# A change to a kernel

A Trainium2 kernel in raw Bass. Each change is traced through the code before it is run; then its result is given, and at the end why.

## The inputs

From the reference program:

~~~python
kernel_name = 'mk_hybrid_d2_jaxref_r8_0025a0'
~~~

The reference program's inputs, by name, type and shape:

~~~text
L0_attn_a_x: float32 [4, 512, 128]
L0_attn_a_Wq: float32 [128, 128]
L0_attn_a_bq: float32 [128]
L0_attn_a_Wk: float32 [128, 128]
L0_attn_a_bk: float32 [128]
L0_attn_a_Wv: float32 [128, 128]
L0_attn_a_bv: float32 [128]
L0_attn_a_Wo: float32 [128, 128]
L0_attn_a_bo: float32 [128]
L0_attn_b_w_cq: float32 [128, 96]
L0_attn_b_g_qnorm: float32 [96]
L0_attn_b_w_dq_nope: float32 [96, 512]
L0_attn_b_w_dq_rope: float32 [96, 1024]
L0_attn_b_w_ckv: float32 [128, 32]
L0_attn_b_g_kvnorm: float32 [32]
L0_attn_b_w_dk_nope: float32 [32, 512]
L0_attn_b_w_dv: float32 [32, 512]
L0_attn_b_w_krope: float32 [128, 64]
L0_attn_b_w_imp: float32 [128, 1]
L0_attn_b_w_selk: float32 [128, 1536]
L0_attn_b_w_selv: float32 [128, 512]
L0_attn_b_w_wink: float32 [128, 1536]
L0_attn_b_w_winv: float32 [128, 512]
L0_attn_b_w_gate: float32 [128, 3]
L0_attn_b_w_proj: float32 [512, 128]
L0_ffn_n1_w: float32 [128]
L0_ffn_n2_w: float32 [128]
L0_ffn_wq: float32 [128, 128]
L0_ffn_wk: float32 [128, 128]
L0_ffn_wv: float32 [128, 128]
L0_ffn_wo: float32 [128, 128]
L0_ffn_qn_w: float32 [8]
L0_ffn_kn_w: float32 [8]
L0_ffn_gate_w: float32 [4, 128]
L0_ffn_e0_up: float32 [256, 128]
L0_ffn_e0_down: float32 [128, 256]
L0_ffn_e1_w1: float32 [256, 128]
L0_ffn_e1_w2: float32 [256, 128]
L0_ffn_e1_down: float32 [128, 256]
L0_ffn_e2_l1: float32 [256, 128]
L0_ffn_e2_l2: float32 [256, 256]
L0_ffn_e2_l3: float32 [256, 256]
L0_ffn_e2_l4: float32 [128, 256]
L0_ffn_e3_down: float32 [128, 128]
L0_ffn_e3_up: float32 [256, 128]
L0_ffn_e3_out: float32 [128, 256]
L1_attn_a_Wq: float32 [128, 128]
L1_attn_a_bq: float32 [128]
L1_attn_a_Wk: float32 [128, 128]
L1_attn_a_bk: float32 [128]
L1_attn_a_Wv: float32 [128, 128]
L1_attn_a_bv: float32 [128]
L1_attn_a_Wbeta: float32 [128, 128]
L1_attn_a_bbeta: float32 [128]
L1_attn_a_Walpha: float32 [128, 128]
L1_attn_a_balpha: float32 [128]
L1_attn_b_w_qkv: float32 [128, 3072]
L1_attn_b_w_gates: float32 [128, 16]
L1_attn_b_w_out: float32 [1024, 128]
L1_ffn_weight: float32 [128, 128]
L1_ffn_bias: float32 [128]
~~~

## The kernel

This version passes the check below. Parts that the changes do not touch are left out, as marked.

~~~python
from contextlib import ExitStack
import numpy as np
import concourse.bass as bass
from concourse import mybir
F32 = mybir.dt.float32
BF16 = mybir.dt.bfloat16
ALU = mybir.AluOpType
ACT = mybir.ActivationFunctionType
AX = mybir.AxisListType
P = 128
BATCH, SEQ, D = 4, 512, 128
NT = SEQ // P
NG = 4
# ... lines 14 to 37 left out
    at, out = 0, {}
# ... lines 39 to 249 left out
def score_max(pe, m, q, k, bank_of, before, done):
    for i in range(NT):
# ... lines 252 to 255 left out
        pe.matmul(bank[:, i * P:(i + 1) * P], m.identb[:], m.mask_qk[:], start=False, stop=True,
                  skip_group_check=True).then_inc(done, 1)
def score_unit(pe, m, q, k, u, bank, done):
    for n, (kt, at) in enumerate(UNITS[u]):
# ... lines 260 to 263 left out
    mm.then_inc(done, 1)
# ... lines 265 to 272 left out
def take_swapped(dve, to, bank, done):
    dve.tensor_copy(to[0:64, :], bank[64:P, :])
    dve.tensor_copy(to[64:P, :], bank[0:64, :]).then_inc(done, 1)
# ... lines 276 to 300 left out
def ffn_attention(nc, m):
# ... lines 302 to 308 left out
    with ExitStack() as ctx:
# ... lines 310 to 312 left out
        with nc.Block() as block:
            @block.tensor
            def _(pe):
# ... lines 316 to 332 left out
                def turn_maxes(g):
                    pe.wait_ge(s["maxed"], 16 * (g + 1))
                    if g:
                        pe.wait_ge(s["augmented"], g)
                    else:
                        pe.wait_ge(s["laid"], 2 * NG)
                    for t in range(NT):
                        mm = pe.transpose(m.ps[7][:, t * P:(t + 1) * P], m.NM[:, g % 2, t, :], m.ident)
                    mm.then_inc(s["max_turned"], 1)
# ... lines 342 to 360 left out
                turn_maxes(0)
                first(4)
                for n in range(17):
                    if n < 16:
                        second(n)
                    if n % 4 == 3 and n < 15:
                        turn_maxes(n // 4 + 1)
# ... lines 368 to 404 left out
            def _(dve):
# ... lines 406 to 431 left out
                def augment(g):
                    dve.wait_ge(s["q_small"], g + 1)
                    dve.wait_ge(s["max_turned"], g + 1)
                    dve.tensor_tensor(m.QTall[:, g, :], m.QTall[:, g, :], m.ps[7][:], ALU.add
                                      ).then_inc(s["augmented"], 1)
# ... lines 437 to 444 left out
                augment(0)
                largest(4)
                for n in range(17):
                    if n % 4 == 3 and n < 15:
                        augment(n // 4 + 1)
# ... lines 450 to 491 left out
def experts(nc, m):
    with ExitStack() as ctx:
# ... lines 494 to 496 left out
        with nc.Block() as block:
            @block.tensor
            def _(pe):
# ... lines 500 to 506 left out
                done = 0
                for n, (name, sources, w, at, func) in enumerate(HIDDEN):
                    if n >= 6:
                        pe.wait_ge(s["hidden"], n - 5)
                    for k, src in enumerate(sources or (None,)):
                        if src:
                            pe.wait_ge(s["hidden"], TILE[src] + 1)
                        rhs = m.hid[:, TILE[src], :] if src else m.YT[:]
# ... lines 515 to 517 left out
                    while outs and outs[0][0] == n:
# ... lines 519 to 522 left out
                        if done == 0:
                            pe.wait_ge(s["logits"], 1)
                        if done >= 2:
                            pe.wait_ge(s["mixed"], 4 * (done - 1))
                        for t in range(NT):
                            r = slice(t * P, (t + 1) * P)
                            pe.matmul(m.ps[6 + done % 2][:, r], m.hid[:, TILE[a], r], m.w[w][:, 0:P],
                                      start=(t == 0), stop=False, skip_group_check=True)
                            mm = pe.matmul(m.ps[6 + done % 2][:, r], m.hid[:, TILE[b], r],
# ... lines 532 to 534 left out
                        done += 1
# ... lines 536 to 615 left out
LATENT, SELECTED, WINDOW = 0, 1, 2
W_Q, W_WIN, W_SEL, W_LATENT = 0, 2, 4, 6
JOBS = [(g, x, j) for g in range(NG)
        for x, j in [(LATENT, j) for j in range(4)] + [(WINDOW, j) for j in range(4)] + [(SELECTED, 0)]]
PER_GROUP = 9
def preparations():
    order, upto = [("q", 0, j) for j in range(4)] + [JOBS[0], JOBS[1]], []
    for k in range(len(JOBS)):
        if k + 2 < len(JOBS):
            order.append(JOBS[k + 2])
# ... lines 626 to 630 left out
PREPS, PREPS_UPTO = preparations()
PREP_AT = {item: n for n, item in enumerate(PREPS)}
FIRST_PREPS = 6
JOB_UNITS = [1 if x == SELECTED else 3 for _, x, _ in JOBS]
UNITS_BEFORE = [sum(JOB_UNITS[:k]) for k in range(len(JOBS) + 1)]
MAXES = [1 if x == SELECTED else NT for _, x, _ in JOBS]
MAXES_BEFORE = [sum(MAXES[:k]) for k in range(len(JOBS) + 1)]
def ends_kind(k):
    g, x, j = JOBS[k]
    return x == SELECTED or j == 3
KINDS_BEFORE = [sum(ends_kind(i) for i in range(k)) for k in range(len(JOBS) + 1)]
def mla_prepare(nc, m):
    with ExitStack() as ctx:
# ... lines 644 to 646 left out
        with nc.Block() as block:
            @block.tensor
            def _(pe):
# ... lines 650 to 665 left out
                for t in range(NT):
                    mm = pe.matmul(m.ps[6][:, 0:3], m.ones[:], m.small[:, 4 * t:4 * t + 3],
# ... lines 668 to 674 left out
                pe.matmul(m.ps[6][:, 8:12], m.t["before"], m.small[:, 20:24], start=True, stop=False,
                          skip_group_check=True)
                for t in range(1, NT):
                    mm = pe.matmul(m.ps[6][:, 8 + t:12], m.ones[:], m.small[:, 20:24 - t],
# ... lines 679 to 686 left out
                for n in range(2 * NT):
# ... lines 688 to 692 left out
                    src = (m.YT if wide else m.NCT)[:, t * P:(t + 1) * P]
                    pe.matmul(m.ps[3 + n % 2][:], src, m.w["m_winv" if wide else "m_dv"],
# ... lines 695 to 699 left out
            def _(act):
# ... lines 701 to 703 left out
                for t in range(NT):
                    act.activation(m.B1[:, t, 0:96], m.ps[1][:, t * P:t * P + 96], ACT.Square,
                                   accum_out=m.small[:, 24 + t:25 + t]).then_inc(s["squares"], 1)
                    act.activation(m.B1[:, t, 96:P], m.ps[1][:, t * P + 96:(t + 1) * P], ACT.Square,
                                   accum_out=m.small[:, 28 + t:29 + t]).then_inc(s["squares"], 1)
                act.wait_ge(s["means"], 1)
                act.activation(m.small[:, 40:48], m.small[:, 32:40], ACT.Sqrt).then_inc(s["roots"], 1)
# ... lines 711 to 713 left out
                act.activation(m.small[:, 52:55], m.small[:, 48:51], ACT.Exp,
                               bias=m.small[:, 51:52]).then_inc(s["gexp"], 1)
# ... lines 716 to 725 left out
            def _(dve):
# ... lines 727 to 734 left out
                link(dve.tensor_scalar(m.small[:, 32:36], m.small[:, 24:28], 1.0 / 96, MLA_EPS,
                                       ALU.mult, ALU.add))
                dve.tensor_scalar(m.small[:, 36:40], m.small[:, 28:32], 1.0 / 32, MLA_EPS,
                                  ALU.mult, ALU.add).then_inc(s["means"], 1)
                dve.wait_ge(s["roots"], 1)
                link(dve.reciprocal(m.small[:, 56:64], m.small[:, 40:48]))
                for t in range(NT):
                    dve.tensor_scalar(m.H[:, t, 0:96], m.ps[1][:, t * P:t * P + 96],
                                      m.small[:, 56 + t:57 + t], None, ALU.mult).then_inc(s["normed"], 1)
                    dve.tensor_scalar(m.H[:, t, 96:P], m.ps[1][:, t * P + 96:(t + 1) * P],
                                      m.small[:, 60 + t:61 + t], None, ALU.mult).then_inc(s["normed"], 1)
                dve.wait_ge(s["gate_sum"], 1)
                dve.tensor_copy(m.small[:, 0:16].rearrange("p (t e) -> p t e", e=4)[:, :, 0:3],
# ... lines 748 to 750 left out
                link(dve.tensor_scalar(m.small[:, 48:51], m.ps[6][:, 0:3], 1.0 / SEQ, None, ALU.mult))
                dve.tensor_reduce(m.small[:, 51:52], m.small[:, 48:51], AX.X, ALU.max, negate=True
                                  ).then_inc(s["gmax"], 1)
                dve.wait_ge(s["gexp"], 1)
                link(dve.tensor_reduce(m.small[:, 55:56], m.small[:, 52:55], AX.X, ALU.add))
                link(dve.reciprocal(m.small[:, 16:17], m.small[:, 55:56]))
                dve.tensor_scalar(m.gates[:], m.small[:, 52:55], m.small[:, 16:17], None, ALU.mult
# ... lines 758 to 783 left out
                dve.tensor_scalar(m.small[:, 20:24], m.own[:, 12:16], KEEP - 0.5, None, ALU.is_lt
# ... lines 785 to 787 left out
                for t in range(NT):
                    dve.tensor_scalar(m.onehot[:, t, :].rearrange("p (r k) -> p r k", k=KEEP),
                                      m.t["iota"].unsqueeze(1).to_broadcast([P, 4, KEEP]),
                                      m.own[:, 16 + t:17 + t], m.small[:, 20 + t:21 + t],
                                      ALU.is_equal, ALU.mult).then_inc(s["onehot"], 1)
                dve.wait_ge(s["vs"], 1)
                dve.scalar_tensor_tensor(
                    m.VS, m.ps[0][:].rearrange("p (g n) -> p g n", g=NG), m.gates[:, 1:2],
                    m.t["block"][:, 0:P].unsqueeze(1).to_broadcast([P, NG, P]), ALU.mult, ALU.mult
                    ).then_inc(s["vs_read"], 1)
        clear(nc, used)
def mla_heads(nc, m, mw):
    scale = 96 ** -0.5
    with ExitStack() as ctx:
        s, used = sems(nc, ctx, "mla", "weights_even weights_odd prep plain roped added small max_scores maxed "
                       "max_turned augmented scores probs numden num_out den_out rden part normed out_sum residual")
        def landed(g):
            return (s["weights_even"], s["weights_odd"])[g % 2]
        def wt(g, part, j):
            at = 384 * part + 96 * j
            return m.mw[:, g % 2, at:at + 96]
        def q_tile(g, j):
            return m.Q[:, (g % 2) * 4 + j, :]
        def k_tile(k):
            _, x, j = JOBS[k]
            return (m.K1 if x == LATENT else m.KW)[0:97, j % 2, :]
        with nc.Block() as block:
            @block.sync
            def _(sp):
                for g in range(NG):
                    if g >= 2:
                        sp.wait_ge(s["prep"], PREP_AT[(g - 2, SELECTED, 0)] + 1)
                    sp.dma_start(m.mw[:, g % 2, :], mw[g]).then_inc(landed(g), 16)
            @block.tensor
            def _(pe):
                def prepare(p):
                    kind, a, b = PREPS[p]
                    g = a if kind == "q" else kind
                    pe.wait_ge(landed(g), 16 * (g // 2 + 1))
                    if p:
                        pe.wait_ge(s["roped"], p)
                    A, B = m.ps[6], m.ps[7]
                    if kind != "q" and a == LATENT:
                        mm = pe.matmul(A[0:96, :], wt(g, W_LATENT, b), m.NCT, start=True, stop=True)
                    elif kind != "q" and a == SELECTED:
                        for k, bank in enumerate((A, B)):
                            for j in range(4):
                                mm = pe.matmul(bank[0:96, KEEP * j:KEEP * j + KEEP], wt(g, W_SEL + k, j),
                                               m.SELT[:, 0:KEEP], start=True, stop=True)
                    else:
                        part, src, j = (W_Q, m.NCT, b) if kind == "q" else (W_WIN, m.YT[:], b)
                        for k, bank in enumerate((A, B)):
                            mm = pe.matmul(bank[0:96, :], wt(g, part + k, j), src, start=True,
                                           stop=True)
                    mm.then_inc(s["prep"], 1)
                def first(k):
                    g, x, j = JOBS[k]
                    pe.wait_ge(s["small"], PREP_AT[JOBS[k]] + 1)
                    if k:
                        pe.wait_ge(s["augmented"], MAXED_ROWS[k])
                    if x == SELECTED:
                        for t in range(NT):
                            for h in range(4):
                                c = t * P + KEEP * h
                                mm = pe.matmul(m.ps[0][:, c:c + KEEP],
                                               m.QB[0:96, 4 * (g % 2) + h, t * P:(t + 1) * P],
                                               m.KSB[0:96, KEEP * h:KEEP * h + KEEP],
                                               start=True, stop=True)
                        mm.then_inc(s["max_scores"], 1)
                    else:
                        def before(i):
                            if i >= 2:
                                pe.wait_ge(s["maxed"], MAXES_BEFORE[k] + i - 1)
                        score_max(pe, m, m.QB[0:96, 4 * (g % 2) + j, :],
                                  (m.K1B if x == LATENT else m.KWB)[0:96, j % 2, :],
                                  lambda i: i % 2, before, s["max_scores"])
                def turn_max(k, h):
                    for t in range(NT):
                        mm = pe.transpose(m.ps[0][:, t * P:(t + 1) * P], m.NMm[:, h, t, :], m.ident)
                    mm.then_inc(s["max_turned"], 1)
                def turn_maxes(k):
                    pe.wait_ge(s["maxed"], MAXES_BEFORE[k + 1])
                    for h in range(4 if JOBS[k][1] == SELECTED else 1):
                        if h:
                            pe.wait_ge(s["augmented"], MAXED_ROWS[k] + h)
                        turn_max(k, h)
# ... lines 874 to 879 stand in the diff
                            pe.wait_ge(s["probs"], n - 1)
                        if x == SELECTED:
                            for h in range(4):
                                mm = pe.matmul(m.ps[2 + n % 2][32 * h:32 * h + 32, :],
                                               m.KS[0:97, KEEP * h:KEEP * h + KEEP],
                                               q_tile(g, h)[0:97, :], start=True, stop=True)
                            mm.then_inc(s["scores"], 1)
                        else:
                            score_unit(pe, m, q_tile(g, j)[0:97, :], k_tile(k), u, m.ps[2 + n % 2],
                                       s["scores"])
                def values(k):
                    g, x, j = JOBS[k]
                    pe.wait_ge(s["probs"], UNITS_BEFORE[k + 1])
                    if (x == SELECTED or j == 0) and KINDS_BEFORE[k]:
                        pe.wait_ge(s["num_out"], KINDS_BEFORE[k])
                        pe.wait_ge(s["den_out"], KINDS_BEFORE[k])
                    if x == SELECTED:
                        pe.matmul(m.ps[4][:], m.VS[:, g, :], m.probs[:, k % 3, 0:SEQ], start=True,
                                  stop=True)
                        for to, at in ((0, 64), (64, 0)):
                            mm = pe.matmul(m.ps[5][to:to + 64, :], m.t["block"][:, at:at + 64],
                                           m.probs[:, k % 3, 0:SEQ], start=True, stop=True)
                    else:
                        v = m.V1 if x == LATENT else m.VW
                        mm = weigh_values(pe, m, m.probs[:, k % 3, :], lambda kt: v[:, kt, 4 * g + j, :],
                                          slice(32 * j, 32 * j + 32),
                                          slice(32 * ((j + 2) % 4), 32 * ((j + 2) % 4) + 32),
                                          m.ps[4], m.ps[5], m.ones[:, 0:32])
                    if ends_kind(k):
                        mm.then_inc(s["numden"], 1)
                for p in range(FIRST_PREPS):
                    prepare(p)
                first(0)
                turn_maxes(0)
                done = FIRST_PREPS
                for k in range(len(JOBS) + 1):
                    if k < len(JOBS):
# ... lines 917 to 926 stand in the diff
                            done += 1
                pe.wait_ge(s["normed"], 3 * NG)
                for g in range(NG):
                    for t in range(NT):
                        mm = pe.matmul(m.ps[0][:, t * P:(t + 1) * P], m.Aall[:, g, t * P:(t + 1) * P],
                                       m.w["m_proj"][:, g * P:(g + 1) * P], start=(g == 0 and t == 0),
                                       stop=(g == NG - 1), skip_group_check=True)
                mm.then_inc(s["out_sum"], 1)
            @block.scalar
            def _(act):
                def augment(k):
                    g, x, j = JOBS[k]
                    for h in range(4 if x == SELECTED else 1):
                        act.wait_ge(s["max_turned"], MAXED_ROWS[k] + h + 1)
                        act.copy(q_tile(g, h if x == SELECTED else j)[96:97, :], m.ps[0][96:97, :]
                                 ).then_inc(s["augmented"], 1)
                def take_num(k):
                    n = KINDS_BEFORE[k]
                    act.wait_ge(s["numden"], n + 1)
                    if n:
                        act.wait_ge(s["normed"], n)
                    act.copy(m.A[:], m.ps[4][:]).then_inc(s["num_out"], 1)
                augment(0)
                for k in range(len(JOBS)):
                    for u in range(JOB_UNITS[k]):
                        n = UNITS_BEFORE[k] + u
                        cols = SEQ if JOBS[k][1] == SELECTED else unit_cols(u)
                        act.wait_ge(s["scores"], n + 1)
# ... lines 955 to 964 stand in the diff
                def rope(p):
                    kind, a, b = PREPS[p]
                    dve.wait_ge(s["prep"], p + 1)
                    if kind != "q" and a == LATENT:
                        dve.tensor_copy(m.K1[64:96, b % 2, :], m.ps[6][64:96, :]).then_inc(s["roped"], 1)
                        return
                    n = SWAPS_BEFORE[p]
                    if kind != "q" and a == SELECTED:
                        heads = lambda x: x.rearrange("p (h k) -> p h k", k=KEEP)
                        A, B = heads(m.ps[6][0:96, 0:P]), heads(m.ps[7][0:96, 0:P])
                        C, S = (m.t[c][:, 0:KEEP].unsqueeze(1).to_broadcast([96, 4, KEEP])
                                for c in ("rope_c", "rope_s"))
                        to, tmp = heads(m.KS[0:96, :]), heads(m.R2[n % 2][0:96, 0:P])
                    else:
                        A, B, C, S = m.ps[6][0:96, :], m.ps[7][0:96, :], m.t["rope_c"], m.t["rope_s"]
                        to = q_tile(a, b)[0:96, :] if kind == "q" else m.KW[0:96, b % 2, :]
                        tmp = m.R2[n % 2][0:96, :]
                    dve.tensor_tensor(to, A, C, ALU.mult).then_inc(s["plain"], 1)
                    if n >= 2:
                        dve.wait_ge(s["added"], n - 1)
                    dve.tensor_tensor(tmp, B, S, ALU.mult).then_inc(s["roped"], 1)
                def largest(k):
                    g, x, j = JOBS[k]
                    if x == SELECTED:
                        dve.wait_ge(s["max_scores"], MAXES_BEFORE[k] + 1)
                        dve.tensor_reduce(m.NMm[:, :, :, 96:97].rearrange("p h t o -> p t (h o)"),
                                          m.ps[0][:].rearrange("p (t h k) -> p t h k", t=NT, h=4),
                                          AX.X, ALU.max, negate=True).then_inc(s["maxed"], 1)
                        return
                    for i in range(NT):
                        dve.wait_ge(s["max_scores"], MAXES_BEFORE[k] + i + 1)
                        dve.tensor_reduce(m.NMm[:, 0, i, 96:97], m.ps[i % 2][:, 0:(i + 1) * P], AX.X,
                                          ALU.max, negate=True).then_inc(s["maxed"], 1)
                def take_den(k):
                    n = KINDS_BEFORE[k]
                    dve.wait_ge(s["numden"], n + 1)
                    take_swapped(dve, m.R, m.ps[5], s["den_out"])
                def norm(k):
                    g, x, j = JOBS[k]
                    n = KINDS_BEFORE[k]
                    dve.wait_ge(s["den_out"], n + 1)
                    dve.reciprocal(m.R[:], m.R[:]).then_inc(s["rden"], 1)
                    dve.wait_ge(s["rden"], n + 1)
                    dve.wait_ge(s["num_out"], n + 1)
                    if x == LATENT:
                        dve.tensor_tensor(m.Aall[:, g, :], m.A[:], m.R[:], ALU.mult
                                          ).then_inc(s["normed"], 1)
                        return
                    dve.tensor_tensor(m.A[:], m.A[:], m.R[:], ALU.mult).then_inc(s["part"], 1)
                    dve.wait_ge(s["part"], n - g)
                    dve.wait_ge(s["normed"], n)
                    dve.tensor_tensor(m.Aall[:, g, :], m.Aall[:, g, :], m.A[:], ALU.add
                                      ).then_inc(s["normed"], 1)
                for p in range(FIRST_PREPS):
                    rope(p)
                largest(0)
                done = FIRST_PREPS
# ... lines 1022 to 1027 stand in the diff
                        rope(done)
                        done += 1
                    if k and ends_kind(k - 1):
                        norm(k - 1)
                take_den(len(JOBS) - 1)
                norm(len(JOBS) - 1)
                dve.wait_ge(s["out_sum"], 1)
                dve.tensor_tensor(flat(m.X), flat(m.X), m.ps[0][:], ALU.add).then_inc(s["residual"], 1)
            @block.gpsimd
            def _(pool):
                for p, (kind, a, b) in enumerate(PREPS):
                    pool.wait_ge(s["roped"], p + 1)
                    if p:
                        pool.wait_ge(s["small"], p)
                    if kind == "q":
                        to, src = m.QB[0:96, 4 * (a % 2) + b, :], q_tile(a, b)[0:96, :]
                    elif a == LATENT:
                        to, src = m.K1B[64:96, b % 2, :], m.K1[64:96, b % 2, :]
                    elif a == WINDOW:
                        to, src = m.KWB[0:96, b % 2, :], m.KW[0:96, b % 2, :]
                    else:
                        to, src = m.KSB[0:96, :], m.KS[0:96, :]
                    if kind == "q" or a != LATENT:
# ... lines 1051 to 1062 stand in the diff
    b.k, b.v, b.vbeta, b.vmean = (m.Q[:, 2 + n, :].rearrange("p (t c) -> p t c", t=NT) for n in range(4))
    b.logits, b.abs = m.B1, m.B2
    b.beta, b.logalpha = (m.PT[:, n, :].rearrange("p (t c) -> p t c", t=NT) for n in range(2))
    b.rep = m.hid[:, 0:2, :].rearrange("p n c -> p (n c)").rearrange("p (n c) -> p n c", n=8)
    b.decay, b.attn = m.hid[:, 2:4, :], m.hid[:, 4:6, :]
    b.state = m.PT[:, 2, 0:256].rearrange("p (c v) -> p c v", c=NT)
    scale = 64 ** -0.5
    with ExitStack() as ctx:
        s, used = sems(nc, ctx, "gla", LN_SEMS + "bcol heads heads_laid proj clipped copied absed exps logs "
                       "chain alpha_mean cum cum_laid curves rep decay_sum decay scores attn vbeta vmean "
                       "delta state intra_sum mem_sum residual")
        with nc.Block() as block:
            @block.tensor
            def _(pe):
                ln_tensor(pe, m, s, 0)
                pe.wait_ge(s["ln_yt"], 1)
                for t in range(NT):
                    pe.matmul(m.ps[3 + t][:], m.YT[:, t * P:(t + 1) * P], m.w["g_wkvab"],
                              start=True, stop=False)
                    pe.matmul(m.ps[3 + t][:], m.ones[0:1, 0:P], m.w["g_brow"], start=False, stop=True
                              ).then_inc(s["proj"], 1)
                for k in range(2):
                    pe.matmul(m.ps[1 + k][:], m.w["g_wqk"][:, k * P:(k + 1) * P], m.YT[:],
                              start=True, stop=True).then_inc(s["heads"], 1)
                pe.wait_ge(s["heads_laid"], 2)
                for h in range(2):
                    for c in range(NT):
                        r = slice(c * P, (c + 1) * P)
                        mm = pe.matmul(m.ps[1 + h][:, r], b.kT[64 * h:64 * h + 64, r],
                                       b.qT[64 * h:64 * h + 64, r], start=True, stop=True)
                    mm.then_inc(s["scores"], 1)
                pe.wait_ge(s["alpha_mean"], 1)
                pe.matmul(m.ps[7][:, 0:8], m.t["upto"], m.own[:, 0:8], start=True, stop=True)
                pe.matmul(m.ps[7][:, 8:16], m.ones[:], m.own[:, 0:8], start=True, stop=True
                          ).then_inc(s["cum"], 1)
                pe.wait_ge(s["rep"], 1)
                pe.wait_ge(s["copied"], 2 * NT)
                for h in range(2):
                    for c in range(NT):
                        r = slice(c * P, (c + 1) * P)
                        pe.matmul(m.ps[3 + h][:, r], b.rep[:, 2 * c + h, :], m.t["upto"],
                                  start=(c == 0), stop=False, skip_group_check=True)
                        mm = pe.matmul(m.ps[3 + h][:, r], m.identb[:], m.mask_kq[:], start=False,
                                       stop=True, skip_group_check=True)
                    mm.then_inc(s["decay_sum"], 1)
                pe.wait_ge(s["vmean"], 1)
                for c in range(NT - 1):
                    mm = pe.matmul(m.ps[5][:, c * P:(c + 1) * P], b.k[:, c, :], b.vmean[:, c, :],
                                   start=True, stop=True)
                mm.then_inc(s["delta"], 1)
                pe.wait_ge(s["vbeta"], 1)
                pe.wait_ge(s["attn"], 2)
                for c in range(NT):
                    for h in range(2):
                        mm = pe.matmul(m.ps[6][:, c * P + 64 * h:c * P + 64 * h + 64],
                                       b.attn[:, h, c * P:(c + 1) * P],
                                       b.vbeta[:, c, 64 * h:64 * h + 64], start=True, stop=True)
                mm.then_inc(s["intra_sum"], 1)
                for c in range(1, NT):
                    pe.wait_ge(s["state"], 2 * c)
                    for h in range(2):
                        q = slice(64 * h, 64 * h + 64)
                        mm = pe.matmul(m.ps[7 * h][:, c * P + 64 * h:c * P + 64 * h + 64],
                                       b.qT[q, c * P:(c + 1) * P], b.state[q, c, :],
                                       start=True, stop=True)
                mm.then_inc(s["mem_sum"], 1)
            @block.scalar
            def _(act):
                ln_scalar(act, m, s)
                ln_copy(act, m, s, 0)
                for t in range(NT):
                    act.wait_ge(s["clipped"], 2 * t + 2)
                    act.activation(b.k[:, t, :], m.ps[3 + t][:, 0:P], ACT.Copy, scale=scale
                                   ).then_inc(s["copied"], 1)
                    act.copy(b.v[:, t, :], m.ps[3 + t][:, P:256]).then_inc(s["copied"], 1)
                act.wait_ge(s["bcol"], 1)
                for k, to in enumerate((b.qT, b.kT)):
                    act.wait_ge(s["heads"], k + 1)
                    act.activation(to, m.ps[1 + k][:], ACT.Identity, scale=scale,
                                   bias=m.small[:, k:k + 1]).then_inc(s["heads_laid"], 1)
# ... lines 1143 to 1148 left out
                act.activation(m.small[:, 32:48], m.small[:, 16:32], ACT.Exp).then_inc(s["curves"], 1)
                for h in range(2):
                    act.wait_ge(s["decay_sum"], h + 1)
                    for c in range(NT):
                        n = 2 * c + h
                        act.activation(b.decay[:, h, c * P:(c + 1) * P],
                                       m.ps[3 + h][:, c * P:(c + 1) * P], ACT.Exp,
                                       bias=m.small[:, 48 + n:49 + n]).then_inc(s["decay"], 1)
            @block.vector
            def _(dve):
# ... lines 1159 to 1163 left out
                dve.tensor_scalar(m.small[:, 0:2], m.w["g_bcol"], scale, None, ALU.mult
# ... lines 1165 to 1185 left out
                link(dve.tensor_copy(m.small[:, 16:32], m.ps[7][:, 0:16]))
                dve.tensor_scalar(m.small[:, 48:56], m.small[:, 16:24], -1.0, None, ALU.mult
                                  ).then_inc(s["cum_laid"], 1)
                link(dve.tensor_reduce(sums(m.own[:, 8:16]), per_head(b.beta), AX.X, ALU.add))
                link(dve.tensor_scalar(m.small[:, 8:16], m.own[:, 8:16], 1.0 / 64, None, ALU.mult))
                dve.wait_ge(s["copied"], 2 * NT)
                dve.tensor_tensor(per_head(b.vmean), per_head(b.v),
                                  sums(m.small[:, 8:16]).unsqueeze(3).to_broadcast([P, NT, 2, 64]),
# ... lines 1194 to 1202 left out
                for c in range(NT - 1):
                    for h in range(2):
# ... lines 1205 to 1209 left out
                        else:
                            dve.wait_ge(s["state"], n - 1)
                            dve.scalar_tensor_tensor(b.state[q, c + 1, :], b.state[q, c, :],
                                                     m.small[q, 40 + n:41 + n], new, ALU.mult, ALU.add
# ... lines 1214 to 1217 left out
                for c in range(1, NT):
                    for h in range(2):
                        n, q = 2 * c + h, slice(64 * h, 64 * h + 64)
                        dve.scalar_tensor_tensor(m.X[:, c, q],
                                                 m.ps[7 * h][:, c * P + 64 * h:c * P + 64 * h + 64],
                                                 m.small[:, 32 + n:33 + n], m.X[:, c, q], ALU.mult,
# ... lines 1224 to 1226 left out
def quantize(dve, link, src, dst, tmp, scales, columns):
# ... lines 1228 to 1230 left out
    value, step, a, c = (t[:, 0:columns] for t in tmp)
    scale, inverse = scales[:, 0:n], scales[:, 16:16 + n]
    link(dve.tensor_reduce(scale, blocks(src), AX.X, ALU.max, apply_absolute_value=True))
    link(dve.tensor_scalar(scale, scale, 1.0 / 7.5, 1e-30, ALU.mult, ALU.max))
    link(dve.reciprocal(inverse, scale))
    link(dve.tensor_tensor(blocks(value), blocks(src), over(inverse), ALU.mult))
# ... lines 1237 to 1248 left out
def quantize_weight(nc, m):
    with ExitStack() as ctx:
        s, used = sems(nc, ctx, "qw", "chain ready turned laid")
        with nc.Block() as block:
            @block.vector
            def _(dve):
# ... lines 1255 to 1259 left out
                quantize(dve, link, m.w["q_w"], m.R[:, 0:P], [m.hid[:, n, :] for n in range(4)],
                         m.small, P).then_inc(s["ready"], 1)
# ... lines 1262 to 1270 left out
def quantized_linear(nc, m):
    with ExitStack() as ctx:
        s, used = sems(nc, ctx, "fp6", LN_SEMS + "chain ready turned laid out_sum residual")
        with nc.Block() as block:
            @block.vector
            def _(dve):
# ... lines 1277 to 1283 left out
                quantize(dve, link, flat(m.Y), flat(m.H), [m.hid[:, n, :] for n in range(4)], m.small,
# ... lines 1285 to 1480 left out
def more_memory(sb, m, b12):
# ... lines 1482 to 1489 left out
    m.S = m.probs[:, 0, 0:768].rearrange("p (g c n) -> p g c n", g=2, c=3)
# ... lines 1491 to 1510 left out
    m.small, m.own, m.gates = sb("small", [P, 64]), sb("own", [P, 20]), sb("gates", [P, 3])
# ... lines 1512 to 1588 left out
    at, cols = offsets(table)
# ... lines 1590 to 1620 left out
    one, zero = np.ones((32, SEQ), np.float32), np.zeros((32, SEQ), np.float32)
# ... lines 1622 to 1688 left out
~~~

## The check

Each version is built for the chip and then run in the instruction-level simulator with its race detector on. The run must end, and the outputs must be finite and agree with the reference within bounds. A version can fail by a data race, a semaphore race, a deadlock, NaN or inf, wrong values, a read of memory that it has not written, or a refusal by the build. The simulator fills memory that was never written with NaN and refuses most reads of bytes that still belong to an earlier tile.

## Change 1, to the kernel above

~~~diff
--- before.py
+++ after.py
@@ -874,6 +874,7 @@
                 def second(k):
                     g, x, j = JOBS[k]
                     pe.wait_ge(s["augmented"], MAXED_ROWS[k + 1])
+                    pe.wait_ge(s["added"], ADDED_FOR[k])
                     for u in range(JOB_UNITS[k]):
                         n = UNITS_BEFORE[k] + u
                         if n >= 2:
@@ -917,10 +918,13 @@
                         second(k)
                     if k + 1 < len(JOBS):
                         first(k + 1)
+                    if k + 2 < len(JOBS):
+                        prepare(done)
+                        done += 1
+                    if k + 1 < len(JOBS):
+                        turn_maxes(k + 1)
                     if k:
                         values(k - 1)
-                    if k + 1 < len(JOBS):
-                        turn_maxes(k + 1)
                     if k < len(JOBS):
                         while done < PREPS_UPTO[k]:
                             prepare(done)
@@ -955,10 +959,10 @@
                         act.activation(m.probs[:, k % 3, UNIT_AT[u]:UNIT_AT[u] + cols],
                                        m.ps[2 + n % 2][:, 0:cols], ACT.Exp, scale=scale
                                        ).then_inc(s["probs"], 1)
+                    if k + 1 < len(JOBS):
+                        augment(k + 1)
                     if k and ends_kind(k - 1):
                         take_num(k - 1)
-                    if k + 1 < len(JOBS):
-                        augment(k + 1)
                 take_num(len(JOBS) - 1)
             @block.vector
             def _(dve):
@@ -1022,6 +1026,9 @@
                 for k in range(len(JOBS)):
                     if k + 1 < len(JOBS):
                         largest(k + 1)
+                    if k + 2 < len(JOBS):
+                        rope(done)
+                        done += 1
                     if k and ends_kind(k - 1):
                         take_den(k - 1)
                     while done < PREPS_UPTO[k]:
@@ -1051,12 +1058,17 @@
                         n = SWAPS_BEFORE[p]
                         tmp = m.R2[n % 2][0:96, 0:src.shape[-1]]
                         pool.wait_ge(s["plain"], n + 1)
+                        pool.tensor_tensor(to, src, tmp, ALU.add).then_inc(s["small"], 1)
                         pool.tensor_tensor(src, src, tmp, ALU.add).then_inc(s["added"], 1)
-                        pool.wait_ge(s["added"], n + 1)
-                    pool.tensor_copy(to, src).then_inc(s["small"], 1)
+                    else:
+                        pool.wait_ge(s["added"], SWAPS_BEFORE[p])
+                        pool.tensor_copy(to, src).then_inc(s["small"], 1)
         clear(nc, used)
 MAXED_ROWS = [sum(4 if x == SELECTED else 1 for _, x, _ in JOBS[:k]) for k in range(len(JOBS) + 1)]
 SWAPS_BEFORE = [sum(not (q[0] != "q" and q[1] == LATENT) for q in PREPS[:p]) for p in range(len(PREPS))]
+ADDED_FOR = [max(SWAPS_BEFORE[p] + (JOBS[k][1] != LATENT or p != PREP_AT[JOBS[k]])
+                 for p in [PREP_AT[JOBS[k]]] + [PREP_AT[("q", JOBS[k][0], j)] for j in range(4)])
+             for k in range(len(JOBS))]
 def gated_attention(nc, m):
     b = Named()
     b.qT, b.kT = m.Q[:, 0, :], m.Q[:, 1, :]
~~~

### Trace

1. Hunks in order.
 - `second(k)` gains `pe.wait_ge(s["added"], ADDED_FOR[k])`.
 - The PE loop issues `prepare(done)` (banks 6 and 7) and `turn_maxes(k + 1)` (bank 0) before `values(k - 1)` (banks 4 and 5).
 - On ACT, `augment(k + 1)` (bank 0 to row 96 of a q tile) goes before `take_num(k - 1)`.
 - The DVE runs one `rope(done)` after `largest(k + 1)` and before `take_den(k - 1)`.
 - Pool writes `to` from `src + tmp` and increments `small`, then updates `src` in place and increments `added`. The wait between them goes. The LATENT branch waits for `added` and copies.
 - The new table `ADDED_FOR` is defined at module level.

2. Does PE's `prepare(done)` at trip k take the same item as DVE's `rope(done)`? After FIRST_PREPS = 6 the order holds q0 to q3 and JOBS[0], JOBS[1]. At k=0 the builder appends JOBS[2] first, at index 6, so both take item 6. Each later trip appends JOBS[k+2] first, and the `while done < PREPS_UPTO[k]` loops finish the trip on both sides. Lines 626 to 630 are left out, so where q items of later groups are appended is not seen. PE and DVE use the same guard `k + 2 < len(JOBS)`. With 36 jobs the last guarded trip is k=33, and trips 34 and 35 take none. The sequences match.

3. Can the reordering deadlock? At k=0, PE runs `second(0)`, `first(1)`, `prepare(6)`, `turn_maxes(1)`. The DVE runs `largest(1)` on what `first(1)` makes, then `rope(6)` on `prep` 7. `prepare(6)` waits for `roped` 6, all issued before the loops. `turn_maxes(1)` waits for `maxed`, already earlier on the DVE. ACT's `augment(1)` follows the exponentials of job 0, which need only `second(0)`.
 Middle trip k=4: `values(3)` ends the first kind and KINDS_BEFORE[3] is 0, so there is no wait on `num_out`. Afterwards `take_num(3)` and `take_den(3)` wait for `numden` 1, which PE issues after `turn_maxes(5)`. `turn_maxes(5)` needs only `largest(5)`, which precedes `take_den(3)`. At k=5, `values(4)` waits for `num_out` 1, made by ACT at the end of trip 4.
 Trip k=7: `turn_maxes(8)` is the SELECTED job, with steps waiting for `augmented` MAXED_ROWS[8]+h. ACT's `augment(8)` supplies each one in turn, and `take_num(6)` is not even called there. At k=8, `take_num(7)` comes after `augment(9)`, while `turn_maxes(9)` precedes `values(7)` on PE. No cycle appears.
 Last: k=35 has no augment, and k=36 does only `values(35)`, served by the final `take_num` and `take_den`.

4. Can the new `added` wait on PE hang? For job 0, `ADDED_FOR` is the maximum of SWAPS_BEFORE[4] = 4 for the LATENT item and 1 to 4 for the q items, so 4. Pool makes four adds from items 0 to 3. For JOBS[4] (WINDOW 0) it is its swap index plus one, and that item was prepared at k=2. Later groups take all four q items, even for LATENT 0. If q3 of a group were prepared after `second` of its LATENT 0, PE would wait for itself. That placement lies in lines 626 to 630. What is printed: `first` for LATENT j waits only for its own item's `small`, so qj must be ready about then; nothing printed fixes q3 ahead of trip 9. This stays a residual doubt. Two q buffers per tile (`g % 2`) make an early placement free of conflict.

5. Does anything still treat `small` as proof that `src` is final? `first` reads only QB, K1B, KWB and KSB, the `to` tiles, all written before their `small`. `second` reads q tiles, KW and KS, covered by `added`. K1 rows 64:96 come from the DVE copy, reached through `roped`, Pool's copy and `small` in `first(k)`. Row 96 comes from `augmented`. No other printed reader of the fp32 tiles remains.

6. Is the in-place add safe behind the reader of `src`? The first Pool op reads `src` and `tmp`; the second writes `src`. It is a write after a read, with no read of a fresh result. The GPSIMD reference in the Trainium skill says core k serves partitions 16k to 16k+15 of every instruction and starts the next one when its own share is finished. Both ops address the same partitions 0:96, so by that page each core on a chip has read its share before it overwrites it; Pool itself waits for nothing between them. The second op does not read `to`, so the removed `pool.wait_ge(s["added"], n + 1)` is not owed by any read.

7. Is `tmp` (R2) released too early, now that it has two readers? `rope` for swap n waits for `added` n-1, so the add of swap n-2 is complete, and it sits behind the `to` op on Pool. By the per-core order above, the earlier op's reads of those partitions are over. The line `dve.wait_ge(s["added"], n - 1)` closes it.

8. Does the earlier rope overwrite a live tile? The item for job k+2 uses slot `b % 2`, that of job k in the same kind. `second(k)` and `first(k)` both precede `prepare(done)` on PE, and matmuls complete in program order. So `prep` proves the reads of K1, KW and the bf16 copies finished. Pool's old write to KW of job k is also before it, because `second(k)` waited for its `added`. KS and KSB were last used one group earlier. For K1, Pool's copy from the old slot is proven by `small` in `first(k)`.

9. PSUM. Banks 6 and 7: `pe.wait_ge(s["roped"], p)` protects both, since `roped` rises after the last DVE read. Bank 0: `turn_maxes(k+1)` waits for `maxed` of all of job k+1, and `first(k+2)` waits for `augmented` MAXED_ROWS[k+2]. Banks 4 and 5: the first matmul of a kind still waits for `num_out` and `den_out`. None of the moved PE blocks shares a bank with another.

10. Row 96 and probabilities. `augment(k+1)` follows the exponentials of job k, which need every `scores` of `second(k)`; so at k=7, `augment(8)` cannot overwrite row 96 of q3 while `second(7)` reads it. `probs` slot k%3 is next written for job k+3, after scores issued behind `values(k)` on PE. NMm is rewritten only after `first(k+2)`, behind the transposes of `turn_maxes(k+1)`.

11. Legality, values and semaphores. The new op is a Pool `tensor_tensor` over SBUF operands, starting at partition 0, shape 96 by 512 or 96 by 128. No PSUM is touched. It rounds the same fp32 sum into `to` that the copy rounded before. `small` and `added` still have one incrementing engine each, in order. The last item is SELECTED and its final `added` is awaited by `second(35)`, so it is not left loose before `clear`. `ADDED_FOR` is defined before any call runs, and its names resolve.

12. Weighing. The riskiest new access is PE reading q, KW and KS in `second` after `small` no longer covers them; `pe.wait_ge(s["added"], ADDED_FOR[k])` closes it. The in-place Pool add ranks next, with only per-core order behind it and no wait on Pool. What remains is the unseen placement of q items, which could give a hang. The forecast is a pass.

Verdict before the run: it passes the check (chance of passing: 86 in 100).

### Result

The version passed the check.

## Why change 1 passed

A near version failed with a data race:

~~~text
RaceCondition: Serialization hazard (Pool instruction with Q7 core 4 reading SBUF partitions 64-79 then Pool instruction with Q7 core 0 reading SBUF partitions 64-79): the earlier instruction is Pool instruction #45 and engine Pool is only synchronized with Pool instructions through #44 when the current instruction issues; two Q7 cores both reading, or both writing, the same 16 SBUF partitions at the same time can corrupt data and hang the Pool engine (seen on trn2 hardware). Make the Pool engine wait for the earlier instruction's completion before it issues the current one.
Earlier instruction:
[cut]
~~~

From that version to this one:

~~~diff
--- before.py
+++ after.py
@@ -1062,4 +1062,5 @@
                         pool.tensor_tensor(src, src, tmp, ALU.add).then_inc(s["added"], 1)
                     else:
+                        pool.wait_ge(s["added"], SWAPS_BEFORE[p])
                         pool.tensor_copy(to, src).then_inc(s["small"], 1)
         clear(nc, used)
~~~

The place most easily broken is the boundary on Pool between an ordinary item and a LATENT item. The adds run on `src` from partition 0, so core 4 reads partitions 64-79. The LATENT copy reads `m.K1[64:96, b % 2, :]`, starting at 64, so core 0 reads those same partitions. The rule comes from the message: two Q7 cores reading the same 16 partitions at once is a hazard. In a Pool compute instruction the Q7 cores are counted from the start partition of the operand.

`pool.wait_ge(s["small"], p)` proves the previous item's `to` add complete, but the in-place add with `added` now comes after it. The inserted `pool.wait_ge(s["added"], SWAPS_BEFORE[p])` covers that last add. For the first LATENT item p is 4 and `SWAPS_BEFORE[4]` is 4, the count of adds of items 0 to 3.

The near version lacks only that line. Its message names core 4, then core 0, on partitions 64-79, with Pool synchronized through #44 but not #45: likely the `to` add and the in-place add.

Going back, `small` is incremented by the LATENT copy itself, so the next item's wait covers it. Before the change, `pool.wait_ge(s["added"], n + 1)` and then `small` on the copy gave the same cover.

On a chip. No chip run of this version is shown, and a pass in the simulator leaves that open.

The trace in hindsight. The forecast was right, but no step reached the boundary that could most easily have broken: step 1 notes the LATENT wait and nothing tests what it prevents. Step 6 is false where it says core k serves partitions 16k to 16k+15 "of every instruction": that is the case of start 0, and in the LATENT copy core 0 reads 64-79. For the two adds that mapping does hold, since both start at 0. Step 12 ranks "the in-place Pool add" second without its clash with the next LATENT copy. Steps 2 and 4 rested on the left-out lines of `preparations`; the pass settles both doubts for the simulator: the item order matches and the `added` wait does not hang.

To carry over. When a change to Pool code moves a semaphore increment ahead of the last instruction of an item, compare the start partitions of that last instruction and the next Pool instruction; if they differ and the ranges overlap, look for a wait that covers the last one.
